# A change to a kernel

A Trainium2 kernel in Tile for eight cores. Each change is traced through the code before it is run; then its result is given, and at the end why.

## The inputs

From the reference program:

~~~python
kernel_name = 'mk_vit_tower_d1_tok_img512_r4_b5b8f3'
~~~

The reference program's inputs, by name, type and shape, before any split over the cores:

~~~text
x: bfloat16 [64, 112, 112, 3]
L0_tok_conv_w: bfloat16 [16, 16, 15, 128]
L0_tok_conv_b: bfloat16 [128]
L0_tok_gamma: bfloat16 [128]
L0_tok_beta: bfloat16 [128]
L0_tok_dense_w: bfloat16 [128, 128]
L0_tok_dense_b: bfloat16 [128]
L0_attn_gamma: bfloat16 [128]
L0_attn_w_qkv: bfloat16 [128, 1536]
L0_attn_w_out: bfloat16 [512, 128]
L0_ffn_Wg: bfloat16 [128, 8]
L0_ffn_W1: bfloat16 [8, 128, 512]
L0_ffn_b1: bfloat16 [8, 512]
L0_ffn_W2: bfloat16 [8, 512, 128]
L0_ffn_b2: bfloat16 [8, 128]
~~~

## The kernel

This version passes the check below.

~~~python
import numpy as np
import ml_dtypes
import concourse.tile as tile
from concourse import mybir
ACT = mybir.ActivationFunctionType
ALU = mybir.AluOpType
AX = mybir.AxisListType
E = mybir.EngineType
BF = mybir.dt.bfloat16
F32 = mybir.dt.float32
NIMG, GRID, D = 8, 7, 128
NT = GRID * GRID
TOK = NIMG * NT
NP = 4
PT = 2 * NT
W = 336
def input_shard_spec():
    return {"x": (("core_a", "core_b", "hbm"), None, None, None)}
def _bf(a):
    return np.asarray(a, dtype=np.float32).astype(ml_dtypes.bfloat16)
def _consts():
    pos = np.arange(NT, dtype=np.float64)
    inv = 1.0 / 10000.0 ** (np.arange(0, 64, 2, dtype=np.float64) / 64)
    fr = np.repeat(pos[:, None] * inv[None, :], 2, axis=-1)
    cos, sin = np.cos(fr).T, np.sin(fr).T
    cs = np.zeros((128, 2, 4, NT), np.float32)
    for h in range(2):
        cs[64 * h:64 * h + 64, 0] = cos[:, None, :]
        cs[64 * h:64 * h + 64, 1] = sin[:, None, :]
    mask = np.zeros((128, 1), np.float32)
    for H in range(2):
        for g in range(2):
            for r in range(32):
                q = r if H == 0 else 24 + r
                ok = (q % 7 != 0) if g == 0 else (q % 7 != 6)
                mask[64 * H + 32 * g + r, 0] = 1.0 if ok else 0.0
    onehot = np.zeros((64, 8, 64), np.float32)
    for h in range(8):
        onehot[h, h, :] = 1.0
    oh = np.zeros((128, 512), np.float32)
    oh[0:64] = onehot.reshape(64, 512)
    oh[64:128] = onehot.reshape(64, 512)
    return _bf(np.eye(128)), _bf(np.concatenate([cs.reshape(128, -1), oh], axis=1)), mask
def kernel(tc: tile.TileContext, ins: dict, outs: list) -> None:
    nc = tc.nc
    HT = 2 * PT
    pre = "L0_"
    x, conv_w = ins["x"], ins[pre + "tok_conv_w"]
    id_np, cs_np, mask_np = _consts()
    id_d = nc.inline_tensor(id_np, name="c_id")
    cs_d = nc.inline_tensor(cs_np, name="c_cs")
    mask_d = nc.inline_tensor(mask_np, name="c_mask")
    out = outs[0]
    with (
        tc.sbuf_pool(name="const", bufs=1) as cp,
        tc.sbuf_pool(name="work", bufs=2) as wp,
        tc.psum_pool(name="ps", bufs=1) as pp,
    ):
        turns = {"n": 0, "late": False, "big": 0}
        big = pp.tile([128, 2, 512], F32, name="ps_big", tag="big", bufs=1)
        def mmt(shape, name, dt=F32, tag=None):
            if tag == "acc":
                return pp.tile(shape, dt, name=name, tag="acc", bufs=1)
            if tag == "r":
                return ep.tile(shape, dt, name=name, tag="r", bufs=4)
            if tag == "mm":
                return pp.tile(shape, dt, name=name, tag="mm", bufs=1)
            if tag == "mm2":
                turns["big"] += 1
                n = int(np.prod(shape[1:]))
                v = big[:, turns["big"] % 2, 0:n * mybir.dt.size(dt) // 4]
                v = v.bitcast(dt) if dt != F32 else v
                return v.rearrange("p (a b) -> p a b", a=shape[1]) if len(shape) > 2 else v
            turns["n"] += 1
            if turns["late"] or turns["n"] % 3 == 0:
                return pp.tile(shape, dt, name=name, tag="mm", bufs=1)
            return mmt(shape, name, dt, tag="mm2")
        early = tc.psum_pool(name="ps_early", bufs=1)
        ep = early.__enter__()
        def bank(shape, name, dt=F32):
            return ep.tile(shape, dt, name=name, tag="r", bufs=4)
        X = cp.tile([128, 10, W], BF, name="X")
        nc.vector.memset(X[0:32, 0, :], 0.0)
        nc.vector.memset(X[96:128, 0, :], 0.0)
        warm = cp.tile([128, 512], BF, name="warm")
        nc.vector.memset(warm[:], 0.0)
        tiny = cp.tile([1, 2], F32, name="tiny")
        wide = cp.tile([128, 9 * 128], BF, name="wide")
        nc.vector.memset(wide[:], 0.0)
        xq = x[:, :, :, :].rearrange("i h w c -> (i h) (w c)").rearrange("(q r) c -> q r c", r=16)
        idt = cp.tile([128, 128], BF, name="idt")
        nc.sync.dma_start(out=idt[:], in_=id_d[:, :])
        for H in range(2):
            q0 = 24 * H
            nc.scalar.dma_start(out=X[64 * H:64 * H + 32, 1:9, :], in_=xq[q0:q0 + 32, 0:8, :])
            nc.sync.dma_start(out=X[64 * H + 32:64 * H + 64, 1:9, :], in_=xq[q0:q0 + 32, 8:16, :])
        nc.gpsimd.dma_start(out=X[64:96, 0, :], in_=xq[23:55, 15, :])
        nc.gpsimd.dma_start(out=X[32:64, 0, :], in_=xq[1:33, 0, :])
        nc.gpsimd.dma_start(out=X[1:32, 0, :], in_=xq[0:31, 15, :])
        nc.gpsimd.dma_start(out=X[96:127, 0, :], in_=xq[25:56, 0, :])
        XB = cp.tile([128, 7, 3, 32], BF, name="XB")
        nc.gpsimd.memset(XB[:], 0.0)
        mask = cp.tile([128, 1], F32, name="mask")
        nc.gpsimd.dma_start(out=mask[:], in_=mask_d[:, :])
        wn = cp.tile([128, 2, 1920], BF, name="wn")
        cw = conv_w[:, :, :, :].rearrange("(h a) b c d -> (a b) h (c d)", h=2)
        for i in range(5):
            eng = nc.scalar if i % 2 == 0 else nc.sync
            eng.dma_start(out=wn[:, :, 384 * i:384 * i + 384], in_=cw[:, :, 384 * i:384 * i + 384])
        cols = cp.tile([128, 4], BF, name="cols")
        cb_c, ga_c, be_c, gq_c = (cols[:, i:i + 1] for i in range(4))
        for i, n in enumerate(("tok_conv_b", "tok_gamma", "tok_beta")):
            nc.gpsimd.dma_start(out=cols[:, i:i + 1], in_=ins[pre + n][:].unsqueeze(1))
        dw = cp.tile([128, 128], BF, name="dw")
        nc.sync.dma_start(out=dw[:], in_=ins[pre + "tok_dense_w"][:, :])
        db = cp.tile([1, 128], BF, name="db")
        nc.sync.dma_start(out=db[:], in_=ins[pre + "tok_dense_b"][:].unsqueeze(0))
        b2 = cp.tile([8, 128], BF, name="b2")
        nc.scalar.dma_start(out=b2[:], in_=ins[pre + "ffn_b2"][:, :])
        wq = cp.tile([128, 1536], BF, name="wq")
        nc.scalar.dma_start(out=wq[:], in_=ins[pre + "attn_w_qkv"][:, :])
        csoh = cp.tile([128, 2 * HT + 512], BF, name="csoh")
        nc.sync.dma_start(out=csoh[:], in_=cs_d[:, :])
        OH = csoh[:, 2 * HT:].rearrange("p (h m) -> p h m", h=8)
        w1n = cp.tile([128, 8, 512], BF, name="w1n")
        w1 = cp.tile([128, 8, 512], BF, name="w1")
        w1s = ins[pre + "ffn_W1"][:, :, :].rearrange("e d f -> d e f")
        nc.sync.dma_start(out=w1n[:, 0:4], in_=w1s[:, 0:4])
        nc.sync.dma_start(out=w1n[:, 4:8], in_=w1s[:, 4:8])
        wo = cp.tile([128, 4, 128], BF, name="wo")
        nc.sync.dma_start(out=wo[:], in_=ins[pre + "attn_w_out"][:, :].rearrange("(m p) d -> p m d", p=128))
        w2 = cp.tile([128, 8, 2, 256], BF, name="w2")
        w2s = ins[pre + "ffn_W2"][:, :, :].rearrange("e (h p k) d -> p e h (k d)", h=2, k=2)
        nc.sync.dma_start(out=w2[:, 0:4], in_=w2s[:, 0:4])
        nc.sync.dma_start(out=w2[:, 4:8], in_=w2s[:, 4:8])
        ident = idt[:]
        sh = [ident] + [wide[:, 128 * i:128 * i + 128] for i in range(6)]
        bm = [wide[:, 768 + 32 * i:768 + 32 * i + 32] for i in range(4)]
        cen = wide[:, 896:1024]
        drop = wide[:, 1024:1152]
        def shifts():
            v = nc.vector
            i3 = ident.rearrange("p (a b) -> p a b", b=16)
            s3 = [None] + [t.rearrange("p (a b) -> p a b", b=16) for t in sh[1:]]
            v.tensor_copy(s3[1][:, :, 0:15], i3[:, :, 1:16])
            v.tensor_copy(s3[2][:, :, 1:16], i3[:, :, 0:15])
            v.tensor_copy(sh[3][:, 0:112], ident[:, 16:128])
            v.tensor_copy(sh[4][:, 16:128], ident[:, 0:112])
            v.tensor_copy(sh[5][:, 112:128], ident[:, 0:16])
            v.tensor_copy(sh[6][:, 0:16], ident[:, 112:128])
            v.tensor_copy(bm[0][:, 0:16], ident[:, 0:16])
            v.tensor_copy(bm[1][:, 0:16], ident[:, 112:128])
            v.tensor_copy(bm[2][:, 16:24], i3[:, :, 0])
            v.tensor_copy(bm[3][:, 24:32], i3[:, :, 15])
            v.tensor_scalar(cen, ident, 1.0 / 128, None, op0=ALU.subtract)
            v.tensor_scalar(drop, ident, ident[:, 127:128], None, op0=ALU.subtract)
        ones = cp.tile([128, 128], BF, name="ones")
        twos = cp.tile([8, 128], BF, name="twos")
        mhalf = cp.tile([128, 2], F32, name="mhalf")
        wg = cp.tile([128, 8], BF, name="wg")
        xnT = [cp.tile([128, 212], BF, name=f"xnT{H}") for H in range(2)]
        qk = [cp.tile([128, 8, 212], BF, name=f"qk{H}") for H in range(2)]
        mx = [cp.tile([128, 128], BF, name=f"mx{p}") for p in range(NP)]
        wi = [cp.tile([PT, 2, 128], BF, name=f"wi{p}") for p in range(NP)]
        va = [cp.tile([128, 8, 65], BF, name=f"v{p}") for p in range(NP)]
        EX = [cp.tile([128, 2, 212], BF, name=f"ex{p}") for p in range(NP)]
        def pool_prep():
            nc.gpsimd.memset(mhalf[:], -0.5)
            nc.gpsimd.dma_start(out=cols[:, 3:4], in_=ins[pre + "attn_gamma"][:].unsqueeze(1))
            for H in range(2):
                nc.gpsimd.memset(xnT[H][:, HT:], 0.0)
                nc.gpsimd.memset(qk[H][:, :, HT:], 0.0)
            for p in range(NP):
                nc.gpsimd.memset(mx[p][:], 0.0)
                nc.gpsimd.memset(va[p][:, :, 64:65], 1.0)
                nc.gpsimd.memset(EX[p][:, :, HT:], 1.0)
                nc.gpsimd.memset(wi[p][:, :, 127:128], 1.0)
            nc.gpsimd.dma_start(out=wg[:], in_=ins[pre + "ffn_Wg"][:, :])
            nc.gpsimd.dma_start(
                out=w1[127:128].rearrange("p e f -> p (e f)"),
                in_=ins[pre + "ffn_b1"][:, :].rearrange("e f -> (e f)").unsqueeze(0))
        order = tc.manual_schedule(engines={E.PE, E.Activation, E.DVE, E.Pool})
        order.__enter__()
        SP = {0: bank([128, 512], "ps_warm")}
        def spin(n):
            for i in range(n):
                nc.tensor.matmul(SP[0][:], lhsT=warm[:, 0:128], rhs=warm[:], start=True, stop=True)
        nc.scalar.activation(tiny[:], warm[0:1, 0:2], ACT.Exp)
        spin(8)
        shifts()
        nc.gpsimd.memset(ones[:], 1.0)
        nc.gpsimd.memset(twos[:], 2.0)
        XJ = cp.tile([128, 7, 8, 48], BF, name="XJ")
        xm = X[:, 1:9, :].rearrange("p a (j e) -> p j a e", j=7)
        for j0, j1 in ((0, 2), (2, 4), (4, 7)):
            nc.vector.tensor_copy(XJ[:, j0:j1], xm[:, j0:j1])
        xj = XJ[:].rearrange("p j a (b c) -> p a j b c", c=3)
        for c in range(3):
            nc.gpsimd.tensor_copy(XB[:, 1:7, c, 16:24], xj[:, :, 0:6, 15, c].rearrange("p a j -> p j a"))
            nc.gpsimd.tensor_copy(XB[:, 0:6, c, 24:32], xj[:, :, 1:7, 0, c].rearrange("p a j -> p j a"))
        pool_prep()
        XT = cp.tile([128, 4, 7, 128], BF, name="XT")
        def chan(h, s):
            return wn[:, h, 384 * s:384 * s + 384]
        def turn(kt):
            rows = 128 if kt < 3 else 96
            tp = bank([128, 7, 128], "ps_xt", BF)
            for j in range(7):
                src = (XJ[:, j].rearrange("p a (b c) -> p (a b) c", c=3)[:, :, kt] if kt < 3
                       else XB[:, j].rearrange("p c b -> p (c b)"))
                nc.tensor.transpose(tp[0:rows, j, :], src, ident)
            if kt % 2 == 0:
                nc.vector.tensor_copy(XT[0:rows, kt], tp[0:rows])
            else:
                nc.scalar.copy(XT[0:rows, kt], tp[0:rows])
        we = cp.tile([128, 2, 3, 128], BF, name="we")
        wb = cp.tile([96, 2, 128], BF, name="wb")
        psw = [mmt([128, 384], f"ps_we{h}") for h in range(2)]
        def fold(s):
            for h in range(2):
                mm = [(sh[s], chan(h, s))]
                if h == 0 and s == 3:
                    mm.append((sh[5], chan(1, 3)))
                if h == 1 and s == 4:
                    mm.append((sh[6], chan(0, 4)))
                for i, (l, r) in enumerate(mm):
                    nc.tensor.matmul(psw[h][:], lhsT=l, rhs=r, start=(s == 0 and i == 0),
                                     stop=(s == 4 and i == len(mm) - 1))
        turn(0)
        turn(1)
        nc.vector.tensor_scalar(
            XB[:, :, :, 0:16], X[:, 0, :].rearrange("p (j b c) -> p j c b", j=7, b=16),
            mask[:, 0:1], None, op0=ALU.mult)
        turn(2)
        fold(0)
        fold(1)
        turn(3)
        gd = cp.tile([128, 128], BF, name="gd")
        nc.vector.tensor_scalar(gd[:], dw[:], ga_c[:, 0:1], None, op0=ALU.mult)
        beb = cp.tile([128, 128], BF, name="beb")
        nc.vector.tensor_scalar(beb[:], ones[:], be_c[:, 0:1], None, op0=ALU.mult)
        gc = cp.tile([128, 129], BF, name="gc")
        nc.vector.memset(gc[:, 128:129], 1.0 / 128)
        biasB = cp.tile([128, 128], F32, name="biasB")
        fold(2)
        fold(3)
        ps = pp.tile([128, 2, 128], F32, name="ps_gc", tag="acc", bufs=1)
        nc.tensor.matmul(ps[:, 0], lhsT=cen, rhs=gd[:], start=True, stop=True)
        nc.tensor.matmul(ps[:, 1], lhsT=beb[:], rhs=dw[:], start=True, stop=False)
        nc.tensor.matmul(ps[:, 1], lhsT=ones[0:1, :], rhs=db[:], start=False, stop=True)
        nc.vector.tensor_copy(gc[:, 0:128], ps[:, 0])
        nc.scalar.copy(biasB[:], ps[:, 1])
        fold(4)
        nc.scalar.copy(we[:, 0].rearrange("p c d -> p (c d)"), psw[0][:])
        nc.vector.tensor_copy(we[:, 1].rearrange("p c d -> p (c d)"), psw[1][:])
        ps = mmt([128, 2, 128], "ps_wb")
        for g in range(2):
            for c in range(3):
                o = ps[32 * c:32 * c + 32, g, :]
                mm = [(bm[0], chan(0, 3)) if g == 0 else (bm[1], chan(1, 4)),
                      (bm[2], chan(g, 1)), (bm[3], chan(g, 2))]
                for i, (l, r) in enumerate(mm):
                    nc.tensor.matmul(o, lhsT=l, rhs=r[:, 128 * c:128 * c + 128],
                                     start=(i == 0), stop=(i == 2), tile_position=(0, 32 * c))
        nc.vector.tensor_copy(wb[:], ps[0:96])
        wr = cp.tile([128, 512, 2], BF, name="wr")
        wrf = wr[:].rearrange("p i two -> p (i two)")
        wv2 = wq[:, 0:1024].rearrange("p (i two) -> p i two", two=2)
        nc.vector.tensor_scalar(wr[:, :, 0], wv2[:, :, 1], -1.0, None, op0=ALU.mult)
        nc.vector.tensor_copy(wr[:, :, 1], wv2[:, :, 0])
        yT = cp.tile([128, TOK], BF, name="yT")
        ysq = cp.tile([128, TOK], BF, name="ysq")
        psy = [bank([128, 196], "ps_y") for H in range(2)]
        for H in range(2):
            for n, kt in enumerate((0, 1, 2, 4, 5, 6, 3, 7)):
                g, c = kt // 4, kt % 4
                a = 68 * H + 32 * g
                if c < 3:
                    l, r = we[:, g, c, :], XT[:, c, :, a:a + 28]
                else:
                    l, r = wb[:, g, :], XT[0:96, 3, :, a:a + 28]
                nc.tensor.matmul(psy[H][:], lhsT=l, rhs=r.rearrange("p j q -> p q j"),
                                 start=(n == 0), stop=(n == 7))
            sl = slice(196 * H, 196 * H + 196)
            nc.vector.tensor_scalar(yT[:, sl], psy[H][:], cb_c[:, 0:1], None, op0=ALU.add)
            nc.vector.tensor_tensor(ysq[:, sl], yT[:, sl], yT[:, sl], op=ALU.mult)
        SP[0] = pp.tile([128, 512], F32, name="ps_spin", tag="acc", bufs=1)
        res = cp.tile([PT, NP, 128], BF, name="res")
        def weights_w1(e):
            ps = bank([128, 512], "ps_w1")
            nc.tensor.matmul(ps[:], lhsT=drop, rhs=w1n[:, e], start=True, stop=True)
            nc.scalar.copy(w1[0:127, e], ps[0:127])
        def rsq(t, tag):
            n = t.shape[1]
            s = wp.tile([PT, n], F32, name="lns_" + tag)
            nc.gpsimd.tensor_tensor(s[:], t[:], mhalf[0:PT, 0:n], op=ALU.pow)
            return s
        H0, H1, WT, T = {}, {}, {}, {}
        def norm1(H):
            ps = mmt([128, 2, 132], "ps_h0")
            for j in range(2):
                ts = slice(PT * (2 * H + j), PT * (2 * H + j) + PT)
                nc.tensor.matmul(ps[0:PT, j, 0:129], lhsT=yT[:, ts], rhs=gc[:], start=True, stop=True)
                nc.tensor.matmul(ps[0:PT, j, 129:130], lhsT=ysq[:, ts], rhs=gc[:, 128:129], start=True, stop=True)
            st = wp.tile([PT, 2, 2], F32, name="st1")
            nc.vector.tensor_copy(st[:], ps[0:PT, :, 128:130])
            nv = wp.tile([PT, 2], F32, name="nv1")
            nc.vector.tensor_tensor(nv[:], st[:, :, 0], st[:, :, 0], op=ALU.mult)
            nc.vector.scalar_tensor_tensor(nv[:], st[:, :, 1], 1e-3, nv[:], op0=ALU.add, op1=ALU.subtract)
            T["n", H] = ps, rsq(nv, "a")
        def norm2(H):
            ps, s1 = T["n", H]
            h0 = wp.tile([PT, 2, 128], F32, name="h0")
            for j in range(2):
                nc.vector.scalar_tensor_tensor(h0[:, j], ps[0:PT, j, 0:128], s1[:, j:j + 1], biasB[0:PT, :],
                                               op0=ALU.mult, op1=ALU.add)
                H0[2 * H + j] = h0[:, j]
            T["n", H] = h0
        def norm2x():
            def dense(j):
                ps, s1 = T["n", 1]
                nc.vector.scalar_tensor_tensor(T["h", 1][:, j], ps[0:PT, j, 0:128], s1[:, j:j + 1], biasB[0:PT, :],
                                               op0=ALU.mult, op1=ALU.add)
            def bn(H, j):
                T["bs", H, j] = wp.tile([PT, 6], F32, name="bst_b", bufs=4)
                nc.vector.bn_stats(T["bs", H, j][:], T["h", H][:, j])
            def ag(H, j):
                nc.vector.bn_aggr(T["mv", H][:, j], T["bs", H, j][:])
            def t1(H):
                T["t", H] = wp.tile([PT, 2], F32, name="lnv_b")
                nc.vector.tensor_scalar(T["t", H][:], T["mv", H][:, :, 1], 1e-5, 1e-16 / 128,
                                        op0=ALU.add, op1=ALU.mult)
            def t2(H):
                t = T["t", H]
                nc.vector.tensor_tensor(t[:], t[:], T["mv", H][:, :, 1], op=ALU.max)
                T["n", H] = T["h", H], T["mv", H], rsq(t, "b")
            T["h", 0] = T["n", 0]
            T["h", 1] = wp.tile([PT, 2, 128], F32, name="h0")
            H0[2], H0[3] = (T["h", 1][:, j] for j in range(2))
            for H in range(2):
                T["mv", H] = wp.tile([PT, 2, 2], F32, name="bmv_b")
            bn(0, 0)
            bn(0, 1)
            ag(0, 0)
            dense(0)
            ag(0, 1)
            bn(1, 0)
            t1(0)
            dense(1)
            t2(0)
            ag(1, 0)
            bn(1, 1)
            ag(1, 1)
            t1(1)
            t2(1)
        def norm2b(H):
            h0 = T["n", H]
            mv = wp.tile([PT, 2, 2], F32, name="bmv_b")
            for j in range(2):
                bs = wp.tile([PT, 6], F32, name="bst_b")
                nc.vector.bn_stats(bs[:], h0[:, j])
                nc.vector.bn_aggr(mv[:, j], bs[:])
            t = wp.tile([PT, 2], F32, name="lnv_b")
            nc.vector.tensor_scalar(t[:], mv[:, :, 1], 1e-5, 1e-16 / 128, op0=ALU.add, op1=ALU.mult)
            nc.vector.tensor_tensor(t[:], t[:], mv[:, :, 1], op=ALU.max)
            T["n", H] = h0, mv, rsq(t, "b")
        def norm3(H):
            h0, mv, s2 = T["n", H]
            xn = wp.tile([PT, 2, 128], BF, name="xn")
            for j in range(2):
                nc.vector.tensor_scalar(xn[:, j], h0[:, j], mv[:, j, 0:1], s2[:, j:j + 1],
                                        op0=ALU.subtract, op1=ALU.mult)
            T["n", H] = xn
        def norm4(H):
            xn = T["n", H]
            tp = mmt([128, 2, PT], "ps_xn", BF)
            for j in range(2):
                nc.tensor.transpose(tp[:, j], xn[:, j], ident[0:PT, 0:PT])
            nc.vector.tensor_scalar(xnT[H][:, 0:HT], tp[:].rearrange("p j t -> p (j t)"), gq_c[:, 0:1], None,
                                    op0=ALU.mult)
        def project(H, m):
            ps = bank([128, 2 * HT], "ps_qk")
            for r in range(2):
                l = wq[:, 128 * m:128 * m + 128] if r == 0 else wrf[:, 128 * m:128 * m + 128]
                nc.tensor.matmul(ps[:, HT * r:HT * r + HT], lhsT=l, rhs=xnT[H][:, 0:HT], start=True, stop=True)
            src = ps
            if (H, m) != (0, 3):
                src = wp.tile([128, 2 * HT], BF, name="raw", bufs=5)
                nc.scalar.copy(src[:], ps[:])
            T["t", H, m] = src
        def turned(H, m):
            tm = wp.tile([128, 2, HT], BF, name="tm", bufs=6)
            nc.vector.tensor_tensor(tm[:].rearrange("p r t -> p (r t)"), T["t", H, m][:], csoh[:, 0:2 * HT],
                                    op=ALU.mult)
            T["t", H, m] = tm
            if m in (0, 4, 1, 5, 2):
                added(H, m, nc.gpsimd)
        def added(H, m, eng=nc.vector):
            tm = T["t", H, m]
            eng.tensor_tensor(qk[H][:, m, 0:HT], tm[:, 0], tm[:, 1], op=ALU.add)
        def values(p):
            H, j = p // 2, p % 2
            ps = bank([128, 512], "ps_v")
            for i in range(2):
                t0 = PT * j + NT * i
                nc.tensor.matmul(ps[64 * i:64 * i + 64, :], lhsT=xnT[H][:, t0:t0 + 64],
                                 rhs=wq[:, 1024:1536], start=True, stop=True, tile_position=(0, 64 * i))
            nc.scalar.copy(va[p][:, :, 0:64], ps[:].rearrange("p (h d) -> p h d", h=8))
        def scores(p):
            H, t0 = p // 2, PT * (p % 2)
            for r in range(2):
                ps = T["s", p, r] = (mmt if p < 2 else bank)([128, 4, NT], "ps_s")
                for m in range(4):
                    for i in range(2):
                        a = t0 + NT * i
                        q = qk[H][64 * r:64 * r + 64, m, a:a + 64]
                        k = qk[H][64 * r:64 * r + 64, 4 + m, a:a + NT]
                        nc.tensor.matmul(ps[64 * i:64 * i + 64, m, :], lhsT=q, rhs=k, start=True, stop=True,
                                         tile_position=(64 * r, 64 * i))
        def rowmax(p):
            for r in range(2):
                nc.vector.tensor_reduce(mx[p][:, 68 * r:68 * r + 4], T["s", p, r][:], axis=AX.X, op=ALU.max,
                                        negate=True)
        def maxima(p):
            tp = mmt([128, 128], "ps_mx", BF, tag="r" if p > 1 else None)
            nc.tensor.transpose(tp[:], mx[p][:], ident)
            mT = wp.tile([128, 128], BF, name="mT")
            if p < 2:
                nc.vector.tensor_copy(mT[:], tp[:])
            else:
                nc.scalar.copy(mT[:], tp[:])
            T["m", p] = mT
        def exps(p):
            H, t0, mT = p // 2, PT * (p % 2), T["m", p]
            for r in range(2):
                ps = mmt([128, 4, NT], "ps_st", tag=None if p < 2 else "mm" if p == 3 and r == 0 else "mm2")
                for m in range(4):
                    for i in range(2):
                        a = t0 + NT * i
                        q = qk[H][64 * r:64 * r + 64, m, a:a + NT]
                        k = qk[H][64 * r:64 * r + 64, 4 + m, a:a + 64]
                        o = ps[64 * i:64 * i + 64, m, :]
                        nc.tensor.matmul(o, lhsT=k, rhs=q, start=True, stop=False, tile_position=(64 * r, 64 * i))
                        nc.tensor.matmul(o, lhsT=OH[64 * r:64 * r + 64, 4 * r + m, :],
                                         rhs=mT[64 * r:64 * r + 64, 64 * i:64 * i + NT],
                                         start=False, stop=True, tile_position=(64 * r, 64 * i))
                nc.scalar.activation(EX[p][:, r, 0:HT], ps[:].rearrange("p m t -> p (m t)"), ACT.Exp, scale=0.125)
        def attend1(p, fs=(0, 1)):
            ex = EX[p]
            if 0 in fs:
                rc = wp.tile([128, 2, 4], F32, name="rc")
                o = wp.tile([128, 8, 64], BF, name="o")
                T["o", p] = rc, o
            rc, o = T["o", p]
            pss = {}
            for f in fs:
                ps = pss[f] = mmt([128, 4, 65], "ps_o", tag=(None, "r", "acc", None)[p])
                for hh in range(4):
                    h = 4 * f + hh
                    m, r = h // 2, h % 2
                    for i in range(2):
                        kp = slice(64 * i, 64 * i + NT)
                        nc.tensor.matmul(ps[64 * i:64 * i + 64, hh, :], lhsT=ex[kp, r, NT * m:NT * m + 64],
                                         rhs=va[p][kp, h, :], start=True, stop=True, tile_position=(64 * i, 64 * i))
            T["ps_o", p] = pss
            if p != 1:
                attend1n(p, fs)
        def attend1n(p, fs):
            rc, o = T["o", p]
            pss = T["ps_o", p]
            for f in fs:
                nc.vector.reciprocal(rc[:, f], pss[f][:, :, 64])
            for f in fs:
                ps = pss[f]
                nc.vector.tensor_tensor(o[:, 4 * f:4 * f + 4], ps[:, :, 0:64],
                                        rc[:, f].unsqueeze(2).to_broadcast([128, 4, 64]), op=ALU.mult)
        def attend1a(p):
            attend1(p, (0,))
        def attend1b(p):
            attend1(p, (1,))
        def attend2(p):
            attend2t(p)
            attend2e(p)
        def attend2t(p):
            rc, o = T["o", p]
            tp = mmt([128, 4, 128], "ps_oT", BF, tag="mm" if p == 1 else None)
            for m in range(4):
                nc.tensor.transpose(tp[:, m], o[:, 2 * m:2 * m + 2].rearrange("p h d -> p (h d)"), ident)
            T["oT", p] = tp
        def attend2e(p):
            tp = T["oT", p]
            oT = wp.tile([128, 4, 2, NT], BF, name="oT")
            src = tp[:].rearrange("p m (i q) -> p m i q", i=2)[:, :, :, 0:NT]
            if p < 1:
                nc.scalar.copy(oT[:], src)
            else:
                nc.vector.tensor_copy(oT[:], src)
            T["o", p] = oT
        def attend3(p, fill=()):
            fill = iter(fill)
            def gap():
                for f in fill:
                    f()
                    break
            oT, h0 = T["o", p], H0[p]
            ps = mmt([128, 128], "ps_h1")
            for m in range(4):
                nc.tensor.matmul(ps[0:PT, :], lhsT=oT[:, m].rearrange("p i q -> p (i q)"), rhs=wo[:, m, :],
                                 start=(m == 0), stop=(m == 3))
            h1 = wp.tile([PT, 128], F32, name="h1", bufs=4)
            nc.vector.tensor_tensor(h1[:], ps[0:PT, :], h0, op=ALU.add)
            gap()
            mv = wp.tile([PT, 2], F32, name="bmv_c")
            bs = wp.tile([PT, 6], F32, name="bst_c")
            nc.vector.bn_stats(bs[:], h1[:])
            gap()
            nc.vector.bn_aggr(mv[:], bs[:])
            gap()
            t = wp.tile([PT, 1], F32, name="lnv_c")
            nc.vector.tensor_scalar(t[:], mv[:, 1:2], 1e-5, None, op0=ALU.add)
            T["o", p] = h1, mv, rsq(t, "c")
        def attend4(p):
            h1, mv, s3 = T["o", p]
            x2 = wp.tile([PT, 128], BF, name="x2", bufs=3)
            nc.vector.tensor_scalar(x2[:], h1[:], mv[:, 0:1], s3[:, 0:1], op0=ALU.subtract, op1=ALU.mult)
            T["o", p] = h1, x2
        def attend5(p):
            h1, x2 = T["o", p]
            tp = mmt([128, PT], "ps_x2", BF)
            nc.tensor.transpose(tp[:], x2[:], ident[0:PT, 0:PT])
            x2T = wp.tile([128, PT], BF, name="x2T")
            if p == 0:
                nc.scalar.copy(x2T[:], tp[:])
            else:
                nc.vector.tensor_copy(x2T[:], tp[:])
            T["o", p] = h1, x2, x2T
        def attend6(p):
            h1, x2, x2T = T["o", p]
            ps = mmt([128, 8], "ps_lg")
            nc.tensor.matmul(ps[0:PT, :], lhsT=x2T[:], rhs=wg[:], start=True, stop=True)
            m8 = wp.tile([PT, 8], F32, name="m8")
            nc.vector.max(m8[:], ps[0:PT, :])
            dd = wp.tile([PT, 1], F32, name="dd")
            nc.vector.tensor_tensor(dd[:], m8[:, 1:2], m8[:, 0:1], op=ALU.subtract)
            T["o", p] = h1, x2, dd
        def attend7(p):
            h1, x2, dd = T["o", p]
            th = wp.tile([PT, 1], F32, name="th")
            nc.scalar.activation(th[:], dd[:], ACT.Tanh, scale=0.5)
            T["o", p] = h1, x2, th
        def attend7b(p):
            h1, x2, th = T["o", p]
            pr = wp.tile([PT, 2], F32, name="pr")
            nc.vector.tensor_scalar(pr[:, 0:1], th[:], -0.5, 0.5, op0=ALU.mult, op1=ALU.add)
            nc.vector.tensor_scalar(pr[:, 1:2], th[:], 0.5, 0.5, op0=ALU.mult, op1=ALU.add)
            for i in range(2):
                nc.vector.tensor_scalar(wi[p][:, i, 0:127], x2[:, 0:127], pr[:, i:i + 1], None, op0=ALU.mult)
            H1[p] = h1
        def attend8(p):
            attend8t(p)
            attend8e(p)
        def attend8t(p):
            tp = mmt([128, 2, 128], "ps_wi", BF, tag="acc" if p == 0 else "mm")
            for i in range(2):
                nc.tensor.transpose(tp[:, i, 0:PT], wi[p][:, i, :], ident[0:PT, 0:PT])
            T["wT", p] = tp
        def attend8e(p):
            tp = T["wT", p]
            wT = wp.tile([128, 2, PT], BF, name="wT", bufs=4)
            nc.vector.tensor_copy(wT[:], tp[:, :, 0:PT])
            WT[p] = wT
        ACC = {}
        def ffn1(p, e):
            rhs = WT[p][:].rearrange("p i t -> p (i t)")
            u = big if (8 * p + e) % 3 == 2 else up.tile([128, 2, 512], F32, name="ps_u", tag="u", bufs=2)
            for s in range(4):
                hh, k = s // 2, s % 2
                nc.tensor.matmul(u[:, hh, 2 * PT * k:2 * PT * k + 2 * PT],
                                 lhsT=w1[:, e, 256 * hh + k:256 * hh + 256:2], rhs=rhs, start=True, stop=True)
            T["u", p, e] = u
        def gelu(p, e):
            u = T["u", p, e]
            g = wp.tile([128, 2, 2, 2, PT], BF, name="g", bufs=6)
            nc.scalar.activation(g[:].rearrange("p h k i t -> p h (k i t)"), u[:, :, 0:4 * PT], ACT.Gelu)
            T["g", p, e] = g
        def ffn1b(p, e):
            g = T["g", p, e]
            gs = wp.tile([128, 2, 2, 1, PT], BF, name="gs", bufs=6)
            eng = nc.gpsimd if 8 * p + e in (1, 4, 7, 9, 12, 15, 17) else nc.vector
            gv = g[:].rearrange("p h k i t -> p (h k) i t")
            eng.tensor_tensor(gs[:].rearrange("p h k i t -> p (h k i) t"), gv[:, :, 0], gv[:, :, 1], op=ALU.add)
            T["g", p, e] = gs, 1
        def ffn2(p, e):
            last = p == NP - 1
            if e == 0:
                acc = ACC[p] = pp.tile([128, 128], F32, name="ps_acc", tag="acc", bufs=1)
                if last:
                    nc.tensor.matmul(acc[0:PT, :], lhsT=twos[:, 0:PT], rhs=b2[:], start=True, stop=False)
                else:
                    nc.tensor.matmul(acc[:, 0:PT], lhsT=b2[:], rhs=twos[:, 0:PT], start=True, stop=False)
            acc = ACC[p]
            g, n = T["g", p, e]
            for s in range(4):
                hh, k = s // 2, s % 2
                w = w2[:, e, hh, 128 * k:128 * k + 128]
                for i in range(n):
                    stop = e == 7 and s == 3 and i == n - 1
                    if last:
                        nc.tensor.matmul(acc[0:PT, :], lhsT=g[:, hh, k, i, :], rhs=w, start=False, stop=stop)
                    else:
                        nc.tensor.matmul(acc[:, 0:PT], lhsT=w, rhs=g[:, hh, k, i, :], start=False, stop=stop)
            if e == 7 and last:
                nc.vector.tensor_tensor(res[:, p, :], acc[0:PT, :], H1[p][:], op=ALU.add)
            elif e == 7:
                aT = wp.tile([128, PT], BF, name="aT")
                nc.vector.tensor_copy(aT[:], acc[:, 0:PT])
                T["a", p] = aT
        def ffn3(p):
            tp = mmt([128, 128], "ps_aT", BF)
            nc.tensor.transpose(tp[0:PT, :], T["a", p][:], ident)
            nc.vector.tensor_tensor(res[:, p, :], tp[0:PT, :], H1[p][:], op=ALU.add)
        def gather(p0, p1):
            n = p1 - p0
            every = cp.tile([PT, 8, n * 128], BF, name=f"every{p0}")
            with tc.collective(replica_groups=[list(range(8))], shared_outs=[every[:]], sems=1) as cc:
                (recv,) = cc.sems
                inc = cc.remote_dma_broadcast_einops(
                    every[:], res[:, p0:p1, :].rearrange("p c d -> p (c d)"), remote_sem=recv,
                    repeat="R p f -> S p R f")
                cc.wait_inc(recv, inc, acquire=[every[:]])
            o = out[:, :, :].rearrange("b n d -> (b n) d").rearrange("(r c p) d -> p r c d", p=PT, c=NP)
            for r in range(0, 8, 4):
                eng = nc.sync if r == 0 or p0 < 3 else nc.scalar
                for c in range(n):
                    eng.dma_start(out=o[:, r:r + 4, p0 + c, :], in_=every[:, r:r + 4, 128 * c:128 * c + 128])
        norm1(0)
        norm1(1)
        spin(1)
        weights_w1(0)
        weights_w1(1)
        norm2(0)
        weights_w1(2)
        weights_w1(3)
        norm2x()
        weights_w1(4)
        weights_w1(5)
        weights_w1(6)
        weights_w1(7)
        norm3(0)
        norm4(0)
        norm3(1)
        seq = (0, 4, 1, 5, 2, 6, 3, 7)
        for n in range(8):
            project(0, seq[n])
            if n == 1:
                norm4(1)
            if n > 0:
                turned(0, seq[n - 1])
            if n == 7:
                added(0, 6)
        project(1, 0)
        turned(0, 7)
        added(0, 3)
        values(0)
        added(0, 7)
        project(1, 4)
        turned(1, 0)
        scores(0)
        rowmax(0)
        project(1, 1)
        turned(1, 4)
        maxima(0)
        project(1, 5)
        turned(1, 1)
        exps(0)
        project(1, 2)
        turned(1, 5)
        attend1(0)
        project(1, 6)
        turned(1, 2)
        project(1, 3)
        turned(1, 6)
        attend2(0)
        turned(1, 3)
        added(1, 6)
        project(1, 7)
        scores(1)
        rowmax(1)
        turned(1, 7)
        attend3(0, (lambda: added(1, 3), lambda: added(1, 7), lambda: maxima(1)))
        values(1)
        scores(2)
        exps(1)
        values(2)
        rowmax(2)
        attend4(0)
        scores(3)
        attend5(0)
        rowmax(3)
        values(3)
        attend6(0)
        maxima(2)
        attend7(0)
        attend1(1)
        attend1n(1, (0,))
        maxima(3)
        exps(2)
        attend7b(0)
        exps(3)
        nc.scalar.activation(tiny[:], warm[0:1, 0:2], ACT.Gelu)
        attend8t(0)
        attend1n(1, (1,))
        attend2t(1)
        attend8e(0)
        attend2e(1)
        early.__exit__(None, None, None)
        turns["late"] = True
        late = tc.psum_pool(name="ps_late", bufs=1)
        up = late.__enter__()
        plan = {}
        stages = (attend1a, attend1b, attend2, attend3, attend4, attend5, attend6, attend7, attend7b, attend8)
        for p, n, ds in ((1, 0, (None,) * 3 + (1, 4, 5, 6, 7, 7, 8)), (2, 0, (1, 3, 7, 9, 12, 13, 14, 15, 15, 16)),
                         (3, 0, (10, 12, 15, 17, 20, 21, 22, 23, 23, 24))):
            for f, d in zip(stages, ds):
                if d is not None:
                    plan.setdefault(n + d, []).append((f, p))
        LAGB, LAG = 3, 5
        for n in range(32 + LAG):
            for f, p in plan.get(n, ()):
                f(p)
            if n < 32:
                ffn1(n // 8, n % 8)
            if 2 <= n < 34:
                gelu((n - 2) // 8, (n - 2) % 8)
            if LAGB <= n < 32 + LAGB:
                ffn1b((n - LAGB) // 8, (n - LAGB) % 8)
            if n >= LAG:
                q = n - LAG
                ffn2(q // 8, q % 8)
                if q in (13, 20, 25):
                    ffn3(q // 8 - 1)
                if q == 21:
                    gather(0, 2)
                if q == 25:
                    gather(2, 3)
        order.__exit__(None, None, None)
        gather(3, 4)
        late.__exit__(None, None, None)
~~~

## The check

Each version is built for the chip and then run in the instruction-level simulator with its race detector on. The run must end, and the outputs must be finite and agree with the reference within bounds. A version can fail by a data race, a semaphore race, a deadlock, NaN or inf, wrong values, a read of memory that it has not written, or a refusal by the build. The simulator fills memory that was never written with NaN and refuses most reads of bytes that still belong to an earlier tile. Tile gives a tile its slot at its first write; tiles of one tag take their slots in the order in which the code first writes them, while other ready work may be reordered; a deadlock over slots is found when the kernel is built. The race detector takes semaphore waits and drains, with what follows from them, as order. Queue order serves between TensorE's matmuls and transposes, except in the row-tile case below; on another engine it does not order a compute instruction's write after an earlier compute instruction's read, whatever the distance. It also counts as data races, when nothing orders them, two engines on one PSUM bank and 32-partition quadrant, reads included; two matmuls from different row tiles of one tiling mode into one bank and quadrant; and two Pool instructions in which different Q7 cores both read or both write the same 16 partitions, the cores being counted from each operand's start partition. A wait on an engine's compute instruction covers its earlier compute instructions. Most reads of SBUF or PSUM bytes last written under another tensor's name are refused, padding included.

## Change 1, to the kernel above

~~~diff
--- before.py
+++ after.py
@@ -56,8 +56,7 @@
         tc.sbuf_pool(name="work", bufs=2) as wp,
         tc.psum_pool(name="ps", bufs=1) as pp,
     ):
-        turns = {"n": 0, "late": False, "big": 0}
-        big = pp.tile([128, 2, 512], F32, name="ps_big", tag="big", bufs=1)
+        turns = {"n": 0, "late": False}
         def mmt(shape, name, dt=F32, tag=None):
             if tag == "acc":
                 return pp.tile(shape, dt, name=name, tag="acc", bufs=1)
@@ -66,17 +65,14 @@
             if tag == "mm":
                 return pp.tile(shape, dt, name=name, tag="mm", bufs=1)
             if tag == "mm2":
-                turns["big"] += 1
-                n = int(np.prod(shape[1:]))
-                v = big[:, turns["big"] % 2, 0:n * mybir.dt.size(dt) // 4]
-                v = v.bitcast(dt) if dt != F32 else v
-                return v.rearrange("p (a b) -> p a b", a=shape[1]) if len(shape) > 2 else v
-            turns["n"] += 1
+                return em.tile(shape, dt, name=name, tag="mm2", bufs=2)
             if turns["late"] or turns["n"] % 3 == 0:
                 return pp.tile(shape, dt, name=name, tag="mm", bufs=1)
             return mmt(shape, name, dt, tag="mm2")
         early = tc.psum_pool(name="ps_early", bufs=1)
         ep = early.__enter__()
+        early2 = tc.psum_pool(name="ps_early2", bufs=1)
+        em = early2.__enter__()
         def bank(shape, name, dt=F32):
             return ep.tile(shape, dt, name=name, tag="r", bufs=4)
         X = cp.tile([128, 10, W], BF, name="X")
@@ -572,7 +568,10 @@
         ACC = {}
         def ffn1(p, e):
             rhs = WT[p][:].rearrange("p i t -> p (i t)")
-            u = big if (8 * p + e) % 3 == 2 else up.tile([128, 2, 512], F32, name="ps_u", tag="u", bufs=2)
+            if (8 * p + e) % 3 == 2:
+                u = um.tile([128, 2, 512], F32, name="ps_u2", tag="u2", bufs=1)
+            else:
+                u = up.tile([128, 2, 512], F32, name="ps_u", tag="u", bufs=2)
             for s in range(4):
                 hh, k = s // 2, s % 2
                 nc.tensor.matmul(u[:, hh, 2 * PT * k:2 * PT * k + 2 * PT],
@@ -713,10 +712,13 @@
         attend2t(1)
         attend8e(0)
         attend2e(1)
+        early2.__exit__(None, None, None)
         early.__exit__(None, None, None)
         turns["late"] = True
         late = tc.psum_pool(name="ps_late", bufs=1)
         up = late.__enter__()
+        late2 = tc.psum_pool(name="ps_late2", bufs=1)
+        um = late2.__enter__()
         plan = {}
         stages = (attend1a, attend1b, attend2, attend3, attend4, attend5, attend6, attend7, attend7b, attend8)
         for p, n, ds in ((1, 0, (None,) * 3 + (1, 4, 5, 6, 7, 7, 8)), (2, 0, (1, 3, 7, 9, 12, 13, 14, 15, 15, 16)),
@@ -745,4 +747,5 @@
                     gather(2, 3)
         order.__exit__(None, None, None)
         gather(3, 4)
+        late2.__exit__(None, None, None)
         late.__exit__(None, None, None)
~~~

### Trace

1. Hunks in order.
 - Setup: `turns` loses the key `big`, and the persistent tile `big` ([128, 2, 512] F32, two banks, tag `big`) is gone from `pp`.
 - `mmt`, branch `mm2`: views of `big` are replaced by `em.tile(..., tag="mm2", bufs=2)`. The removed lines end with `turns["n"] += 1`, which stood outside the `mm2` branch, just before the `% 3` test.
 - A new pool `early2`, bound to `em`, opens after `early`.
 - `ffn1`: each third `u` comes from `um.tile(..., tag="u2", bufs=1)`, the others from `up` as before.
 - After `attend2e(1)`: `early2` exits before `early`; then `late` and `late2` open, binding `up` and `um`.
 - End: `late2` exits before `late`.

2. Names and nesting. Is any removed name still read? `turns["big"]` occurred only in the removed lines. `big` was read in `mmt` and `ffn1`, both rewritten. `em` is assigned before the first `mmt` call, and `um` before the loop that calls `ffn1`. Pools close in the reverse of their opening order. Nothing fails here.

3. PSUM space. Early phase: `pp` holds `mm` 1 bank and `acc` 1; `ep` holds `r` with 4; `em` holds `mm2` with 2. The total is 8 of 8 banks. Late phase: `pp` 2, `up` 2 x 2 banks = 4, `um` 2, again 8. The count fits, as the Trainium skill's page on PSUM gives 8 banks of 2 KiB per partition.

4. The counter. `turns["n"]` is set to 0 at the start. What raises it now? The only increment was the deleted line `turns["n"] += 1`; `mmt` and `turns["late"] = True` are the remaining uses, and neither alters `n`. So `turns["n"] % 3 == 0` evaluates 0 % 3 == 0, true on every call. Each `mmt` call with tag None returns `pp.tile(..., tag="mm", bufs=1)`. The line `return mmt(shape, name, dt, tag="mm2")` is never reached. Tag `mm2` serves only the explicit requests in `exps(2)` (r = 0, 1) and `exps(3)` (r = 1).

5. In the version before, the first calls went n = 1, 2 to `mm2` (the two halves of `big`), n = 3 to `mm`, and so on. Now every one of them shares a single slot. The question is whether two of those tiles are ever needed at once.

6. The first untagged calls: `psw = [mmt([128, 384], f"ps_we{h}") for h in range(2)]`. Both tiles carry tag `mm`, with one slot between them. `ps_we0` takes the slot at its first write, the matmul in `fold(0)` with h = 0, `start=True`. The next PE instruction is `fold(0)` with h = 1, the first write of `ps_we1`, which needs the slot of `ps_we0` to be released.

7. When is `ps_we0` released? After all its accessors: the matmuls of `fold(1)`, `fold(2)`, `fold(3)` (two for h = 0, with `sh[5]`), `fold(4)`, and then `nc.scalar.copy(we[:, 0]..., psw[0][:])`. All of those matmuls are written after the `fold(0)` h = 1 matmul.

8. Could the scheduler run the h = 0 matmuls of the later folds first and so free the slot? `order = tc.manual_schedule(engines={E.PE, E.Activation, E.DVE, E.Pool})` was entered earlier, before `spin(8)`, and is left only after the main loop. PE is among its engines, so its instructions stand in written order. The h = 1 matmul of `fold(0)` stays ahead of `fold(1)`.

9. That closes a cycle. `ps_we1`'s first write waits for the release of `ps_we0`; the release waits for the ACT copy; the copy waits for `fold(4)` h = 0 on PE; that matmul sits on PE behind `ps_we1`'s first write. No data, timing or queue depth breaks it.

10. Other double uses of the slot. `norm1(0)` and `norm1(1)` each take a `ps_h0`. The second's matmuls need the first freed by `norm2(0)` on DVE, but DVE has `nc.vector.tensor_copy(st[:], ps[0:PT, :, 128:130])` of `norm1(1)` ahead of `norm2(0)`, and it needs those matmuls. That is a second cycle.

11. `attend1(0)` passes tag None, so its `ps_o` for f = 0 and f = 1 share `mm`. The f = 1 matmuls wait for the product that reads `pss[0]`, yet on DVE `nc.vector.reciprocal(rc[:, f], pss[f][:, :, 64])` for f = 1 is ahead of that product. A third cycle.

12. `scores(0)` also takes two `mm` tiles. Here the r = 1 matmuls wait only for `rowmax` r = 0, which needs only r = 0 matmuls, and the DVE work ahead of it, such as `turned(1, 0)`, reads `raw` made from earlier PE work. That pair merely serialises.

13. The late phase. Untagged calls already went to `mm` there through `turns["late"]`, so the lost counter has no effect. The third-trip `u2` tiles (n = 2, 5, 8, ...) wait for the `gelu` three trips before, e.g. n = 5 for `gelu` of n = 2, issued at trip 4. Between `u` tiles n = 0, 1, 3, the tile of n = 3 waits for `gelu` of n = 0, issued at trip 2. No cycle arises from this part.

14. Weighing. The pool split itself is sound in banks and lifetimes, but the deleted counter line sends both fold accumulators to one slot under a fixed PE order. This is certain on every schedule and is met when slots are allocated at build, before any data race, bad read or value can be seen. The forecast is a deadlock over the `mm` slot, met first at `ps_we1`.

Verdict before the run: it deadlocks (chance of passing: 2 in 100).

### Result

The version deadlocked.

~~~text
concourse.bass_interp.DeadlockException: Deadlock detected!
Tile ps_we1_248 (needed by I-278, InstMatmult from kernel.py::223) is waiting for a slot of tag 'mm' of pool 'ps' (bufs=1); all of that tag's slots are held by ps_we0_247.
If the tiles on a line above must be live at the same time, raise bufs= for their tag or give some of them another tag.
Core 0, ins I-279, InstMatmult from kernel.py::223 deadlocked waiting for instruction I-278, InstMatmult from kernel.py::223 to start in instruction I-279
Core 0, ins I-280, InstMatmult from kernel.py::223 deadlocked waiting for instruction I-279, InstMatmult from kernel.py::223 to start in instruction I-280
Core 0, ins I-282, InstMatmult from kernel.py::207 deadlocked waiting for instruction I-280, InstMatmult from kernel.py::223 to start in instruction I-282
Core 0, ins I-283, InstMatmult from kernel.py::207 deadlocked waiting for instruction I-282, InstMatmult from kernel.py::207 to start in instruction I-283
Core 0, ins I-284, InstMatmult from kernel.py::207 deadlocked waiting for instruction I-282, InstMatmult from kernel.py::207 to start in instruction I-284
Core 0, ins I-285, InstMatmult from kernel.py::207 deadlocked waiting for instruction I-283, InstMatmult from kernels/tile_own_2
~~~

## Trying a fix

Step 4 names the fault and steps 6 to 9 its cycle: `ps_we1_248` (I-278) waits for the one slot of tag `mm`, held by `ps_we0_247`. The deleted `turns["n"] += 1` has to return, before the `% 3` test; it also cures the pairs of steps 10 and 11.

~~~diff
--- before.py
+++ after.py
@@ -67,4 +67,5 @@
             if tag == "mm2":
                 return em.tile(shape, dt, name=name, tag="mm2", bufs=2)
+            turns["n"] += 1
             if turns["late"] or turns["n"] % 3 == 0:
                 return pp.tile(shape, dt, name=name, tag="mm", bufs=1)
~~~

Counts 1 and 2 send `ps_we0` and `ps_we1` to the two `mm2` slots, 4 and 5 do so for `ps_h0`, and 13 and 14 for the pair in `attend1(0)`. Banks stay at 8 in both phases. The new risk is a read of bytes that only another view of `big` had written, yet each reader takes only regions its own matmuls write. The handover from `early2` to `late2` remains as a small doubt. Chance of passing: 92 in 100.

The patched version passed the check.

The run confirms that the restored counter and the new pools pass together; the patched version was not run on a chip. The patch cures the fault and gives up no part of the change: `early2`, `late2` and the tags `mm2` and `u2` remain. The small doubt about the handover to `late2` did not come true in this check. The pool hunks were not tested one by one.

## Why change 1 failed

The deciding rule, that a tile takes its slot at its first write, is stated under "The check"; the single slot comes from the code's `bufs=1`. Before the change, the counter gave n = 1 and 2 to the two halves of `big`, so both fold accumulators could be live together. The build stops while the instructions are being ordered, so no program exists and nothing reaches a chip.

The trace in hindsight. Step 4 decided it, with steps 6 to 9 closing the cycle; these hold. The further cycles of steps 10 and 11 lie behind the first and were not run. The patched version does not have them, since both pairs fall on `mm2` with its two slots. The bank sums of step 3 (2 + 4 + 2 = 8, and 2 + 4 + 2 = 8) and the late pools of step 13 are borne out by the patched version, which keeps them and passes.

To carry over. When a change replaces a hand-rotated buffer by pool tags, check that each counter the tag choice depends on is still advanced, and count whether more tiles that must be alive at once then fall on one tag than its `bufs` allows, given the order in which the engines run.
